# A change to a kernel

A Trainium2 kernel in raw Bass. Each change is traced through the code before it is run; then its result is given, and at the end why.

## The inputs

From the reference program:

~~~python
kernel_name = 'mk_cond_seq_d2_seqx_r2_607cf9'
~~~

The reference program's inputs, by name, type and shape:

~~~text
x: float32 [4, 1024, 512]
cond_256: float32 [4, 128]
L0_cond_norm_w: float32 [512, 128]
L0_cond_up_w: float32 [4096, 512]
L0_cond_down_w: float32 [512, 2048]
L1_cond_Wd: float32 [128, 512]
L1_cond_bd: float32 [128]
L1_cond_Wu: float32 [512, 128]
L1_cond_bu: float32 [512]
L1_cond_Wdd: float32 [65536, 128]
L1_cond_bdd: float32 [65536]
L1_cond_Wdu: float32 [65536, 128]
L1_cond_bdu: float32 [65536]
~~~

## The kernel

This version passes the check below. Parts that the changes do not touch are left out, as marked.

~~~python
from contextlib import ExitStack
import concourse.bass as bass
from concourse import mybir
F32 = mybir.dt.float32
F16 = mybir.dt.float16
BF16 = mybir.dt.bfloat16
F8 = mybir.dt.float8e4
I32 = mybir.dt.int32
ALU = mybir.AluOpType
ACT = mybir.ActivationFunctionType
AX = mybir.AxisListType
P = 128
ROUND = 1.5 * 2.0 ** 23
# ... lines 14 to 19 stand in the diff
    C = cond.shape[1]
    FF = down_w.shape[1]
    BN = Wd.shape[0]
    N = NB * L
    CH = 512
    NCH = N // CH
    TT = CH // P
    KD = D // P
    FT = FF // P
    HB = C // 32
    GROUPS = 16
    UNITS, NAT, NATT = 128, 3, 5
    assert C == P and BN == P and D == CH and L == 2 * CH and NB == 4 and FT == 16 and TT == 4 and KD == 4
    xt = x.rearrange("b l d -> (b l) d")
    ot = out.rearrange("b l d -> (b l) d")
    x1_dram = nc.dram_tensor("x1_scratch", (N, D), F32, kind="Internal").ap()
    delta_dram = nc.dram_tensor("delta_scratch", (GROUPS, P, 512), F32, kind="Internal").ap()
    delta_of = delta_dram.rearrange("g (t q b) (y k m) -> y b (g t) k q m", t=4, q=8, b=NB, y=2, k=2)
    def rows(ap, c):
        return ap[bass.ds(c * CH, CH), :].rearrange("(t p) d -> p t d", p=P)
    with ExitStack() as ctx:
        def sb(name, shape, dt):
            return ctx.enter_context(nc.sbuf_tensor(name, shape, dt))
        def sem(name):
            return ctx.enter_context(nc.semaphore(name))
        w_hi_reg = sb("w_hi", [P, KD * FF], F32)
        w_lo_reg = sb("w_lo", [P, KD * FF], F32)
        w_hi = w_hi_reg[:, :].bitcast(F16).rearrange("p (k f) -> p k f", k=KD)
        w_lo = w_lo_reg[:, :].bitcast(F16).rearrange("p (k f) -> p k f", k=KD)
        wqT = sb("wqT", [P, FT, D], F8)
        base_wd = sb("base_wd", [P, KD * BN], F32)
        base_wu = sb("base_wu", [P, D], F32)
# ... lines 52 to 56 left out
        xh = x_halves[:, :, 0]
        xl = x_halves[:, :, 1]
        xn = sb("xn", [P, TT, D], F32)
        xn_lo = xn[:, :, :].bitcast(F16)[:, :, 0:D]
        xn_hi = sb("xn_hi", [P, TT, D], F16)
        sc_row = sb("sc_row", [P, D], F32)
        xr = sb("xr", [P, 2, D], F32)
# ... lines 64 to 70 left out
        bu_bc = sb("bu_bc", [P, D], F32)
        identf = sb("identf", [P, P], F32)
        identb = sb("identb", [P, P], BF16)
        ones = sb("ones", [P, P], F32)
        cond_rows = sb("cond_rows", [NB, C], F32)
        condT = sb("condT", [P, NB], F32)
        cond4 = sb("cond4", [P, HB, NB], F32)
        cond_diag = sb("cond_diag", [P, HB, 32], F32)
        sc = sb("sc", [P, KD, NB], F32)
        sc_now = sb("sc_now", [P, KD], F32)
        sc_abs = sb("sc_abs", [P, KD, NB], F32)
        absmax = sb("absmax", [P, 1], F32)
        allmax = sb("allmax", [P, 1], F32)
        max_diag = sb("max_diag", [1, 1], F32)
# ... lines 85 to 91 stand in the diff
        winv = sb("winv", [P, 2 * FT], F32)
        ss = sb("ss", [P, TT], F32)
        rstd = sb("rstd", [P, TT], F32)
        mhalf = sb("mhalf", [P, TT], F32)
# ... lines 96 to 104 left out
        bank = [ctx.enter_context(nc.psum_tensor(f"bank{i}", [P, 512], F32)) for i in range(8)]
        GATE, VAL = [bank[0], bank[1]], [bank[2], bank[3]]
        Y, HY, TA, TB = bank[4:8]
        def upn(jj, i):
            o = (jj % 3) * 1024 + i * 512
            return qreg[:, o:o + 512]
# ... lines 111 to 115 left out
        def down_rows(dt):
            o = (4, 8, 12, 8)[dt]
            return h[:, o:o + 4, :].rearrange("p a b -> p (a b)")
        base = [s_bc[:, :], xr[:, 0, :], piece(0), piece(1)]
# ... lines 120 to 126 stand in the diff
        down_T = w_lo_reg[:, 0:2 * CH].rearrange("p (a t) -> p a t", a=2)
        delta_d = delta_reg[:, 0:2, :].rearrange("p s e -> p (s e)").rearrange("p (b d) -> p b d", b=NB)
        delta_u = delta_reg[:, 2:4, :].rearrange("p s e -> p (s e)").rearrange("p (k b n) -> p k b n", k=KD, b=NB)
        wd_all = delta_reg[:, 4:6, :].rearrange("p s e -> p (s e)").rearrange("p (b c) -> p b c", b=NB)
        wu_all = delta_reg[:, 6:8, :].rearrange("p s e -> p (s e)").rearrange("p (b d) -> p b d", b=NB)
        x1_bank = [GATE[0], VAL[0], GATE[1], VAL[1]]
        up_bank = [HY, TB, Y, TB]
        down_bank = [TA, HY] + [TA] * (NCH - 2)
        cond_rep = xr[0:NB, 0, :]
        ident_ready, consts_ready = sem("ident_ready"), sem("consts_ready")
        small_in, base_in, cond_in = sem("small_in"), sem("base_in"), sem("cond_in")
        setup_pe, setup_act, setup_dve = (sem(n) for n in ("setup_pe", "setup_act", "setup_dve"))
        max_turned, max_found, max_spread = sem("max_turned"), sem("max_found"), sem("max_spread")
# ... lines 140 to 146 stand in the diff
        piece_in = [sem(f"piece_in{i}") for i in range(2)]
        piece_biased, piece_quant, mean_step, base_done = (sem(n) for n in (
# ... lines 149 to 154 stand in the diff
            "gate_full", "val_full", "gelu_done", "h_done", "abs_done", "max_done"))
        absrun_turned, max_read, scale_step, s_turned, s_bc_done = (sem(n) for n in (
            "absrun_turned", "max_read", "scale_step", "s_turned", "s_bc_done"))
        h_scaled, q_done = sem("h_scaled"), sem("q_done")
        nat_turned, delta_mm, stage_full, stage_free = (sem(n) for n in (
            "nat_turned", "delta_mm", "stage_full", "stage_free"))
        delta_back, delta_turned, layers_ready = (sem(n) for n in ("delta_back", "delta_turned", "layers_ready"))
        xr_in = [sem(f"xr_in{i}") for i in range(2)]
        xr_last = [sem(f"xr_last{t}") for t in range(TT)]
        x1_out = [sem(f"x1_out{i}") for i in range(2)]
        y_full, y_done = sem("y_full"), sem("y_done")
        bu_in, bd_in = sem("bu_in"), sem("bd_in")
        x1_in = [sem(f"x1_in{i}") for i in range(2)]
        x1_turned, x1T_done = sem("x1_turned"), sem("x1T_done")
        round_added, q_done_act = sem("round_added"), sem("q_done_act")
        x1_biased, down_full, relu_done, up_full, up_done = (sem(n) for n in (
            "x1_biased", "down_full", "relu_done", "up_full", "up_done"))
        out_done = [sem(f"out_done{i}") for i in range(2)]
# ... lines 173 to 212 left out
        def _(sp):
            def load_x(c):
                if c == 1:
                    sp.wait_ge(ta_full, KD)
                else:
                    sp.wait_ge(x_turned, 32 * TT * (c - 1))
                sp.dma_start(xn[:, :, :], rows(xt, c)).then_inc(x_in, 16)
            def turn_x(n, t):
                cols = slice(t * P, (t + 1) * P)
                sp.wait_ge(x_hi_done, KD + TT * (n - 1) + t + 1)
                sp.dma_start(xh[:, n % 2, :, cols], xn_hi[:, t, :], transpose=True).then_inc(x_turned, 16)
                sp.wait_ge(x_lo_done, TT * (n - 1) + t + 1)
                sp.dma_start(xl[:, n % 2, :, cols], xn_lo[:, t, :], transpose=True).then_inc(x_turned, 16)
            def load_up(jj):
                if jj >= 3:
                    sp.wait_ge(w_turned, 2 * (jj - 2))
                for i in range(2):
                    r = (jj + FT * i) * P
                    sp.dma_start(upn(jj, i), up_w[r:r + P, :]).then_inc(upn_in[jj % 3], 16)
# ... lines 232 to 235 left out
            def load_pieces(i):
                for p in (2 * i, 2 * i + 1):
                    if i == 0 and p == 0:
                        sp.wait_ge(ta_full, TA_BASE + 2)
# ... lines 240 to 280 left out
            def store_out(c, par):
                sp.wait_ge(up_done, TT * (c + 1))
                sp.dma_start(rows(ot, c), out_buf[:, par, :, :]).then_inc(out_done[par], 16)
            def run(c, par, b):
                first, last = is_first(c), b is None
                for j in range(FT):
# ... lines 287 to 293 left out
                    if last and j == 4:
                        sp.wait_ge(x_turned, 32 * TT * c)
                        load_x1(0, 0)
                        sp.wait_ge(val_full, FT * c)
# ... lines 298 to 324 left out
            for t in range(TT):
                sp.dma_start(xn[:, t, :], xt[t * P:(t + 1) * P, :]).then_inc(x0_in[t], 16)
# ... lines 327 to 332 left out
            sp.dma_start(base[1], bdd.rearrange("(n d) -> n d", d=D)).then_inc(base_in, 16)
# ... lines 334 to 342 left out
            sp.dma_start(bu_bc[:, :], bu.rearrange("(a d) -> a d", a=1).to_broadcast([P, D])).then_inc(bu_in, 16)
# ... lines 344 to 364 left out
            for par in range(2):
                sp.wait_ge(out_done[par], 16 * (NCH // 2 + (TT - 1) * par))
        @block.gpsimd
        def _(pool):
            pool.memset(identf[:, :], 0.0).then_inc(ident_ready, 1)
            pool.memset(identb[:, :], 0.0).then_inc(ident_ready, 1)
            pool.wait_ge(ident_ready, 2)
            for m in (identf, identb):
                pool.affine_select(out=m[:, :], in_=m[:, :], compare_op=ALU.not_equal, fill=1.0, base=0,
                                   pattern=[[-1, P]], channel_multiplier=1).then_inc(ident_ready, 1)
            pool.memset(stage[:, :], 0.0).then_inc(stage_free, 16)
            pool.memset(ones[:, :], 1.0).then_inc(consts_ready, 1)
            pool.memset(mhalf[:, :], -0.5).then_inc(consts_ready, 1)
# ... lines 378 to 389 stand in the diff
            for c in range(NCH):
                par = c % 2
                pool.wait_ge(x1_turned, KD * (c + 1))
                if c >= 2:
                    pool.wait_ge(out_done[par], 16 * (c // 2))
                for t in range(TT):
                    pool.tensor_tensor(out_buf[:, par, t, :], x1_buf[par][:, t, :], bu_bc[:, :],
                                       ALU.add).then_inc(x1_biased, 1)
        @block.scalar
        def _(act):
            def square_x(n, par, t):
                if is_first(n):
# ... lines 402 to 408 stand in the diff
                    act.wait_ge(sc_copied, 1)
# ... lines 410 to 423 stand in the diff
                for i in range(2):
                    m = 2 * jj + i
# ... lines 426 to 433 stand in the diff
                                   w_bank(jj)[i][:, :].rearrange("p (k f) -> p k f", k=KD), ACT.Copy).then_inc(w_hi_done, 1)
            def copy_pieces(i):
                dt, f0 = i // 2, 8 * (i % 2)
                act.wait_ge(ta_full, TA_PIECE + i + 1)
                act.activation(wqT[:, f0:f0 + 8, dt * P:(dt + 1) * P],
                               TA[:, :].bitcast(BF16).rearrange("p (f d) -> p f d", f=8), ACT.Copy, saturate=False).then_inc(ta_freed, 1)
            def round_pair(c, k0):
                for k in (k0, k0 + 1):
                    act.wait_ge(h_scaled, FT * c + k + 1)
                    act.activation(h[:, k, :], h[:, k, :], ACT.Copy, bias=ROUND).then_inc(round_added, 1)
                for k in (k0, k0 + 1):
                    act.wait_ge(round_added, FT * c + k + 1)
                    act.activation(q[:, k, :], h[:, k, :], ACT.Copy, bias=-ROUND).then_inc(q_done, 1)
            def copy_scales(c):
                act.wait_ge(s_turned, c + 1)
                act.activation(s_bc[:, :], TB[:, :], ACT.Copy).then_inc(s_bc_done, 1)
            def read_sums(m):
                act.wait_ge(delta_mm, m + 2)
                act.wait_ge(stage_free, 16 * (m // 2 + 1))
                act.activation(stage[:, :], HY[:, :], ACT.Copy).then_inc(stage_full, 1)
            def run(c, par, b):
                first, last = is_first(c), b is None
                for j in range(FT):
# ... lines 457 to 463 stand in the diff
                                   scale=desc[:, 2 * j + 1:2 * j + 2]).then_inc(gelu_done, 1)
                    if first and j + 2 < FT:
                        w_hi_half(j + 2)
                    if first and j + 3 < FT:
# ... lines 468 to 474 left out
                    if not last:
                        for t in squares_in(c, j):
                            square_x(c + 1, 1 - par, t)
# ... lines 478 to 481 left out
                    if first and 7 <= j < 15:
                        for p in (2 * (j - 7), 2 * (j - 7) + 1):
# ... lines 484 to 486 left out
                            act.activation(piece(p), piece(p), ACT.Copy, scale=wtot[:, 2:3], bias=ROUND).then_inc(piece_biased, 1)
                    if first and j >= 8:
                        copy_pieces(j - 8)
                    if first and j < 6:
                        for m in {4: (4, 5), 5: (6, 7)}.get(j, (j,)):
                            act.wait_ge(rows_in[m // 2], 16)
                            half = down_rows(m // 2)[:, FF // 2 * (m % 2):FF // 2 * (m % 2 + 1)]
                            act.activation(half, half, ACT.Abs, accum_out=wabs[:, m:m + 1]).then_inc(rows_summed, 1)
                    for m in batch_at(c, j):
                        if m % 2 == 1:
                            read_sums(m)
            act.wait_ge(ident_ready, 3)
# ... lines 499 to 511 stand in the diff
            def copy_x1(c, par, slices=range(KD)):
                if not (c < 2) and 0 in slices:
                    act.wait_ge(down_full, c - 1)
                for k in slices:
                    act.wait_ge(x1_turned, KD * c + k + 1)
                    act.activation(x1T[:, par, k, :], x1_bank[k][:, :], ACT.Copy).then_inc(x1T_done, 1)
            def relu_down(c, par):
# ... lines 519 to 521 left out
                act.activation(down_T[:, par, :], down_bank[c][:, :], ACT.Relu, bias=bdc[:, 0:1]).then_inc(relu_done, 1)
            def round_tiles(m0, m1):
                for m in range(m0, m1):
                    k = 2 * m + 1
                    act.wait_ge(h_scaled, FT * (NCH - 1) + k + 1)
                    act.activation(h[:, k, :], h[:, k, :], ACT.Copy, bias=ROUND).then_inc(round_added, 1)
                    act.wait_ge(round_added, FT * (NCH - 1) + m + 1)
                    act.activation(q[:, k, :], h[:, k, :], ACT.Copy, bias=-ROUND).then_inc(q_done_act, 1)
# ... lines 530 to 543 left out
                    copy_x1(c + 1, (c + 1) % 2)
        @block.vector
        def _(dve):
# ... lines 547 to 578 stand in the diff
                    dve.wait_ge(sc_copied, 1)
                dve.wait_ge(x_hi_done, k + 1)
                dve.scalar_tensor_tensor(xl[:, 0, k, :], x_bank(k)[:, :], sc_now[:, k:k + 1], xh[:, 0, k, :],
# ... lines 582 to 588 stand in the diff
            def x_lower(n, t):
                dve.wait_ge(x_hi_done, KD + TT * (n - 1) + t + 1)
                dve.tensor_tensor(xn_lo[:, t, :], xn[:, t, :], xn_hi[:, t, :], ALU.subtract).then_inc(x_lo_done, 1)
            def finish_max(c):
# ... lines 593 to 599 left out
                dve.tensor_scalar(s4[:, :], rs[:, :], 127.0, None, ALU.mult).then_inc(scale_step, 1)
                dve.tensor_scalar(fy[:, :], mc[:, :], wtot[:, 3:4], None, ALU.mult).then_inc(scale_step, 1)
            def quantise(c, k0):
                if k0 == 0:
                    dve.wait_ge(s_bc_done, c + 1)
                for k in (k0, k0 + 1):
                    dve.tensor_tensor(h[:, k, :], h[:, k, :], s_bc[:, :], ALU.mult).then_inc(h_scaled, 1)
            def quant_pieces(i):
# ... lines 608 to 610 left out
                if i > 0:
                    dve.wait_ge(ta_full, TA_PIECE + i)
# ... lines 613 to 631 left out
            def layer_of_batch(b):
                dve.wait_ge(delta_turned, 2 * b + 1)
                dve.scalar_tensor_tensor(wd_all[:, b, :], HY[:, :], DELTA_SCALE, base_wd[:, :],
                                         ALU.mult, ALU.add).then_inc(layers_ready, 1)
                dve.wait_ge(delta_turned, 2 * b + 2)
                dve.scalar_tensor_tensor(wu_all[:, b, :], TB[:, :], DELTA_SCALE, base_wu[:, :],
                                         ALU.mult, ALU.add).then_inc(layers_ready, 1)
            def residual(c, t, bank):
# ... lines 640 to 646 left out
                dve.scalar_tensor_tensor(rows, bank[:, :], fy[:, t:t + 1], rows,
                                         ALU.mult, ALU.add).then_inc(y_done, 1)
# ... lines 649 to 651 left out
            def run(c, par, b):
                first, last = is_first(c), b is None
                for j in range(FT):
# ... lines 655 to 662 left out
                    if not first and 10 <= j < 10 + TT:
                        residual(c - 1, j - 10, Y)
                    if j > 0:
# ... lines 666 to 672 stand in the diff
                        dve.tensor_copy(base_wd[:, :], TA[:, :]).then_inc(ta_freed, 1)
                    if first and j == 3:
                        dve.wait_ge(ta_full, TA_BASE + 2)
                        dve.tensor_copy(base_wu[:, :], TA[:, :]).then_inc(ta_freed, 1)
                    if first and j == 7:
                        dve.wait_ge(ta_full, TA_MEAN + 1)
                        dve.tensor_scalar(wtot[:, 1:2], TA[:, 0:1], 1.0 / (D * FF), 1e-5, ALU.mult,
                                          ALU.max).then_inc(ta_freed, 1)
                        dve.wait_ge(ta_freed, TA_MEAN + 1)
                        dve.reciprocal(wtot[:, 2:3], wtot[:, 1:2]).then_inc(mean_step, 1)
                        dve.tensor_scalar(wtot[:, 3:4], wtot[:, 1:2], 1.0 / 127.0, None, ALU.mult).then_inc(mean_step, 1)
# ... lines 684 to 698 stand in the diff
                    if first and j == 0:
                        dve.wait_ge(base_in, 64)
                        for i in (0, 2):
                            dve.scalar_tensor_tensor(base[i], base[i + 1], DELTA_SCALE, base[i], ALU.mult, ALU.add).then_inc(base_done, 1)
# ... lines 703 to 707 left out
                    if not last:
                        if j == mean_slot(c):
                            mean_square(c + 1)
# ... lines 711 to 715 left out
            dve.tensor_copy(cond_rep.rearrange("b (a r c) -> b a r c", a=HB, r=4),
                            cond_rows[:, :].rearrange("b (a c) -> b a c", a=HB).unsqueeze(2).to_broadcast([NB, HB, 4, 32])
                            ).then_inc(cond_spread, 1)
# ... lines 719 to 728 stand in the diff
            dve.wait_ge(setup_dve, 1)
# ... lines 730 to 772 stand in the diff
                    dve.wait_ge(up_full, TT * c + t + 1)
                    dve.wait_ge(x1_biased, TT * c + t + 1)
                    o = out_buf[:, par, t, :]
                    dve.tensor_tensor(o, up_bank[t][:, :], o, ALU.add).then_inc(up_done, 1)
            def quantise_last(k0):
                c = NCH - 1
                for k in (k0, k0 + 1):
                    dve.tensor_tensor(h[:, k, :], h[:, k, :], s_bc[:, :], ALU.mult).then_inc(h_scaled, 1)
                dve.wait_ge(h_scaled, FT * c + k0 + 1)
                dve.tensor_scalar(q[:, k0, :], h[:, k0, :], ROUND, ROUND, ALU.add, ALU.subtract).then_inc(q_done, 1)
# ... lines 783 to 790 left out
            residual(NCH - 1, 3, x1_bank[3])
            add_up(1, 1)
            for c in range(2, NCH):
# ... lines 794 to 805 stand in the diff
                        pe.wait_ge(w_lo_done, m - 1)
                    for k in range(KD):
                        mm = pe.transpose(w_bank(jj)[i][:, k * P:(k + 1) * P], upn(jj, i)[:, k * P:(k + 1) * P], identf[:, :])
                    mm.then_inc(w_turned, 1)
            def spread_row(b):
                pe.wait_ge(ta_freed, ta_row(b))
                for k in range(KD):
                    mm = pe.transpose(TA[:, k * P:(k + 1) * P], sc[:, k, b:b + 1].to_broadcast([P, P]), identf[:, :])
                mm.then_inc(ta_full, 1)
            def turn_pieces(i):
                pe.wait_ge(piece_quant, 4 * i + 4)
                pe.wait_ge(ta_freed, TA_PIECE + i)
                for p in (2 * i, 2 * i + 1):
                    for a in range(4):
# ... lines 820 to 834 stand in the diff
                    pe.wait_ge(stage_full, m // 2 + 1)
                cols = slice(256 * (m % 2), 256 * (m % 2) + 256)
                for a in range(HB):
                    for t in range(4):
                        mm = pe.matmul(HY[32 * t:32 * t + 32, cols], cond_diag[:, a, :], natT[:, (4 * m + t) % NATT, :, a, :],
                                       start=(a == 0), stop=(a == HB - 1))
                mm.then_inc(delta_mm, 1)
            def turn_deltas(b):
                if b == 0:
                    pe.wait_ge(delta_back, 16 * NB * (2 + KD))
# ... lines 845 to 848 left out
                for k in range(KD):
                    mm = pe.transpose(HY[:, k * P:(k + 1) * P], delta_d[:, b, k * P:(k + 1) * P], identf[:, :])
                mm.then_inc(delta_turned, 1)
                if b > 0:
                    pe.wait_ge(layers_ready, 2 * b)
                for k in range(KD):
                    mm = pe.transpose(TB[:, k * P:(k + 1) * P], delta_u[:, k, b, :], identf[:, :])
                mm.then_inc(delta_turned, 1)
            def turn_absrun(c):
                pe.wait_ge(max_done, FT * (c + 1))
                if c == NCH - 1:
                    pe.wait_ge(layers_ready, 2 * NB)
                for t in range(TT):
                    mm = pe.transpose(TB[:, t * P:(t + 1) * P], absrun[:, t * P:(t + 1) * P], identf[:, :])
                mm.then_inc(absrun_turned, 1)
            def spread_scales(c):
                pe.wait_ge(scale_step, 4 * c + 3)
                for t in range(TT):
                    mm = pe.transpose(TB[:, t * P:(t + 1) * P], s4[:, t:t + 1].to_broadcast([P, P]), identf[:, :])
                mm.then_inc(s_turned, 1)
            def down_products(c, t):
                if t == 0:
                    pe.wait_ge(ta_freed, TA0)
# ... lines 872 to 874 left out
                for f in range(FT):
                    mm = pe.matmul(Y[:, :], q[:, f, t * P:(t + 1) * P], wqT[:, f, :], start=(f == 0), stop=(f == FT - 1))
                mm.then_inc(y_full, 1)
            def last_down_products():
                for f in range(FT):
# ... lines 880 to 883 left out
                    for t in range(TT):
                        mm = pe.matmul(x1_bank[t][:, :], q[:, f, t * P:(t + 1) * P], wqT[:, f, :], start=(f == 0), stop=(f == FT - 1))
                        if f == FT - 1:
                            mm.then_inc(y_full, 1)
            def run(c, par, b):
                first, last = is_first(c), b is None
                if not first:
                    pe.wait_ge(x_turned, 32 * TT * c)
# ... lines 892 to 902 stand in the diff
                        delta_products(m)
                    if last and 10 <= j < 14:
                        turn_deltas(j - 10)
                    if first and j in (2, 3):
                        if j == 2:
                            pe.wait_ge(base_done, 2)
                        pe.wait_ge(ta_freed, TA_BASE + j - 2)
# ... lines 910 to 917 stand in the diff
                        pe.wait_ge(mean_step, 1)
                        pe.wait_ge(ta_freed, TA_MEAN)
                        pe.matmul(TA[:, 0:1], ones[:, :], wtot[:, 0:1], start=True, stop=True).then_inc(ta_full, 1)
                    if not (first and j < 2):
                        pe.wait_ge(h_done, n - 1)
                    up_products(par, j, VAL[j % 2], val_full)
                    if not first and j == 0:
                        spread_scales(c - 1)
                    if row_in(c, j):
                        spread_row(b)
                    if first and j >= 8:
# ... lines 929 to 945 stand in the diff
            mm.then_inc(setup_pe, 1)
            keep_busy(6)
            pe.wait_ge(setup_act, 1)
            pe.wait_ge(cond_copied, 2)
# ... lines 950 to 970 stand in the diff
                    pe.wait_ge(x1_in[par], 16 * (b + 1))
                for k in slices:
                    if c == 2:
# ... lines 974 to 978 left out
                    for t in range(TT):
                        mm = pe.transpose(x1_bank[k][:, t * P:(t + 1) * P], x1_buf[par][:, t, k * P:(k + 1) * P], identf[:, :])
                    mm.then_inc(x1_turned, 1)
            def down_layer(c, b, par):
# ... lines 983 to 986 left out
                for k in range(KD):
                    mm = pe.matmul(down_bank[c][:, :], wd_all[:, b, k * BN:(k + 1) * BN], x1T[:, par, k, :], start=(k == 0), stop=(k == KD - 1))
                mm.then_inc(down_full, 1)
            def up_layer(c, b, par):
                pe.wait_ge(relu_done, c + 1)
                for t in range(TT):
# ... lines 993 to 998 left out
                    pe.matmul(up_bank[t][:, :], down_T[:, par, t * P:(t + 1) * P],
# ... lines 1000 to 1036 left out
~~~

## The check

Each version is built for the chip and then run in the instruction-level simulator with its race detector on. The run must end, and the outputs must be finite and agree with the reference within bounds. A version can fail by a data race, a semaphore race, a deadlock, NaN or inf, wrong values, a read of memory that it has not written, or a refusal by the build. The simulator fills memory that was never written with NaN and refuses most reads of bytes that still belong to an earlier tile. The race detector takes semaphore waits and drains, with what follows from them, as order. Queue order serves between TensorE's matmuls and transposes, except in the row-tile case below; on another engine it does not order a compute instruction's write after an earlier compute instruction's read, whatever the distance. It also counts as data races, when nothing orders them, two engines on one PSUM bank and 32-partition quadrant, reads included; two matmuls from different row tiles of one tiling mode into one bank and quadrant; and two Pool instructions in which different Q7 cores both read or both write the same 16 partitions, the cores being counted from each operand's start partition. A wait on an engine's compute instruction covers its earlier compute instructions. Most reads of SBUF or PSUM bytes last written under another tensor's name are refused, padding included.

## Change 1, to the kernel above

~~~diff
--- before.py
+++ after.py
@@ -14,6 +14,8 @@
 DELTA_SCALE = 0.1
 EPS = 1e-6
 X_BITS = 9
+EXPONENT = 0x7F800000
+ONE_EXPONENT = 2.0 ** 23
 W_BITS = 14
 def conditioned_block(nc, x, cond, norm_w, up_w, down_w, Wd, bd, Wu, bu, Wdd, bdd, Wdu, bdu, out):
     NB, L, D = x.shape
@@ -85,7 +87,6 @@
         max_row = sb("max_row", [1, 1], F32)
         pow2 = sb("pow2", [P, 1], F32)
         inv2 = sb("inv2", [P, 1], F32)
-        exps = sb("exps", [P, 1], I32)
         desc = sb("desc", [P, 2 * FT], F32)
         wss = sb("wss", [P, 2 * FT], F32)
         wexp = sb("wexp", [P, 2 * FT], I32)
@@ -120,7 +121,7 @@
         def w_bank(jj):
             return (GATE[1], VAL[1]) if jj == 1 else (Y, TB)
         def x_bank(k):
-            return (GATE[0], TA, VAL[0], HY)[k]
+            return (GATE[1], TA, VAL[0], HY)[k]
         x1_buf = [xn, x_split[:, 0, :].rearrange("p (t d) -> p t d", t=TT)]
         x1T = w_hi_reg[:, 0:2 * KD * CH].rearrange("p (a k t) -> p a k t", a=2, k=KD)
         out_buf = w_hi_reg[:, 2 * KD * CH:].rearrange("p (a t d) -> p a t d", a=2, t=TT)
@@ -140,7 +141,7 @@
         desc_done, cond_spread, cond_turned, cond_copied, cond_ready, sc_copied = (sem(n) for n in ("desc_done", "cond_spread", "cond_turned", "cond_copied", "cond_ready", "sc_copied"))
         nat_in = [sem(f"nat_in{t}") for t in range(NAT)]
         upn_in = [sem(f"upn_in{i}") for i in range(3)]
-        w_squared, w_expd, w_scaled, w_turned = sem("w_squared"), sem("w_expd"), sem("w_scaled"), sem("w_turned")
+        w_squared, w_expd, w_scaled, w1_scaled, w_turned = sem("w_squared"), sem("w_expd"), sem("w_scaled"), sem("w1_scaled"), sem("w_turned")
         w_hi_done, w_lo_done = sem("w_hi_done"), sem("w_lo_done")
         rows_in = [sem(f"rows_in{i}") for i in range(4)]
         rows_summed = sem("rows_summed")
@@ -149,6 +150,7 @@
             "piece_biased", "piece_quant", "mean_step", "base_done"))
         x0_in = [sem(f"x0_in{t}") for t in range(TT)]
         x_in, x_squared, ms_done, x_rstd, x_scaled = sem("x_in"), sem("x_squared"), sem("ms_done"), sem("x_rstd"), sem("x_scaled")
+        x2_squared, x2_scaled = sem("x2_squared"), sem("x2_scaled")
         ta_full, ta_freed, x_hi_done, x_lo_done, x_turned = (sem(n) for n in (
             "ta_full", "ta_freed", "x_hi_done", "x_lo_done", "x_turned"))
         gate_full, val_full, gelu_done, h_done, abs_done, max_done = (sem(n) for n in (
@@ -378,12 +380,15 @@
             pool.memset(cond_diag[:, :, :], 0.0).then_inc(consts_ready, 1)
             pool.wait_ge(consts_ready, 3)
             def norm_x(n):
-                pool.wait_ge(ms_done, n + 1)
+                pool.wait_ge(ms_done, n + 2)
                 pool.tensor_tensor(rstd[:, :], ss[:, :], mhalf[:, :], ALU.pow).then_inc(x_rstd, 1)
             def run(c, par, b):
                 if b is not None:
                     norm_x(c + 1)
-            norm_x(0)
+            for i in range(2):
+                two = slice(2 * i, 2 * i + 2)
+                pool.wait_ge(ms_done, i + 1)
+                pool.tensor_tensor(rstd[:, two], ss[:, two], mhalf[:, two], ALU.pow).then_inc(x_rstd, 1)
             chunks(run)
             pool.wait_ge(bu_in, 16)
             pool.wait_ge(h_scaled, FT * NCH)
@@ -402,7 +407,7 @@
                     act.wait_ge(x0_in[t], 16)
                 elif t == 0:
                     act.wait_ge(x_in, 16 * n)
-                    act.wait_ge(x_rstd, n)
+                    act.wait_ge(x_rstd, n + 1)
                 act.activation(xl[:, par, t, :].bitcast(BF16), xn[:, t, :], ACT.Square, accum_out=ss[:, t:t + 1]).then_inc(x_squared, 1)
             def x_hi_first(k):
                 if k == 0:
@@ -410,14 +415,14 @@
                 act.wait_ge(ta_full, k + 1)
                 act.activation(xh[:, 0, k, :], x_bank(k)[:, :], ACT.Copy, scale=sc_now[:, k:k + 1]).then_inc(x_hi_done, 1)
             def x_high(n, t):
-                act.wait_ge(x_scaled, TT * n + t + 1)
+                act.wait_ge(x_scaled, TT * n + t)
                 if t == 0 and n > 1:
                     act.wait_ge(x_turned, 32 * TT * (n - 1))
                 act.activation(xn_hi[:, t, :], xn[:, t, :], ACT.Copy).then_inc(x_hi_done, 1)
             def copy_row(b):
                 act.wait_ge(ta_full, ta_row(b) + 1)
                 if b > 0:
-                    act.wait_ge(x_scaled, TT * 2 * b)
+                    act.wait_ge(x_scaled, TT * 2 * b - 1)
                 act.activation(sc_row[:, :], TA[:, :], ACT.Copy).then_inc(ta_freed, 1)
             def w_square(jj):
                 act.wait_ge(upn_in[jj % 3], 32 * (jj // 3 + 1))
@@ -426,8 +431,8 @@
                     if m > 0:
                         act.wait_ge(w_squared, m)
                     act.activation(xr[:, 1, :], upn(jj, i), ACT.Square, accum_out=wss[:, m:m + 1]).then_inc(w_squared, 1)
-            def w_hi_half(jj):
-                for i in range(2):
+            def w_hi_half(jj, halves=range(2)):
+                for i in halves:
                     m, ft = 2 * jj + i, jj + FT * i
                     act.wait_ge(w_turned, m + 1)
                     act.activation(w_hi[:, :, ft * P:(ft + 1) * P],
@@ -457,7 +462,7 @@
                     n = FT * c + j
                     act.wait_ge(gate_full, n + 1)
                     if first:
-                        act.wait_ge(desc_done, max(1, j - 1))
+                        act.wait_ge(desc_done, max(1, j))
                     if not (first and j < 2):
                         act.wait_ge(max_done, n - 1)
                     act.activation(g[:, j % 2, :], GATE[j % 2][:, :], ACT.Gelu,
@@ -499,13 +504,20 @@
             act.activation(unused[:, :], identf[:, 0:1], ACT.Gelu).then_inc(stage_full, 1)
             act.wait_ge(setup_pe, 1)
             act.activation(g[:, 1, :], GATE[0][:, :], ACT.Copy).then_inc(setup_act, 1)
-            for t in range(TT - 2):
+            for t in (0, 1, 3):
                 square_x(0, 0, t)
             w_square(0)
+            act.wait_ge(x_rstd, 2)
+            act.activation(xn[:, 2, :], xn[:, 2, :], ACT.Copy, scale=rstd[:, 2:3]).then_inc(x2_scaled, 1)
             w_square(1)
-            w_hi_half(0)
-            for k in range(KD):
+            x_hi_first(0)
+            w_hi_half(0, (0,))
+            for k in range(1, KD):
                 x_hi_first(k)
+            w_hi_half(0, (1,))
+            for i in range(2):
+                act.wait_ge(w_expd, 6)
+                act.activation(upn(1, i), upn(1, i), ACT.Copy, scale=winv[:, 2 + i:3 + i]).then_inc(w1_scaled, 1)
             w_square(2)
             w_hi_half(1)
             chunks(run)
@@ -547,32 +559,29 @@
             def w_exponents(jj):
                 a, b = 2 * jj, 2 * jj + 2
                 dve.wait_ge(w_squared, 2 * jj + 2)
-                dve.tensor_scalar(wexp[:, a:b], wss[:, a:b].bitcast(I32), 24, None,
-                                  ALU.logical_shift_right).then_inc(w_expd, 1)
-                dve.wait_ge(w_expd, 5 * jj + 1)
-                dve.tensor_scalar(winv[:, a:b].bitcast(I32), wexp[:, a:b], -1.0, 190.0 + W_BITS,
+                dve.tensor_scalar(wexp[:, a:b], wss[:, a:b].bitcast(I32), 24, 23,
+                                  ALU.logical_shift_right, ALU.logical_shift_left).then_inc(w_expd, 1)
+                dve.wait_ge(w_expd, 3 * jj + 1)
+                dve.tensor_scalar(winv[:, a:b].bitcast(I32), wexp[:, a:b], -1.0, (190.0 + W_BITS) * ONE_EXPONENT,
                                   ALU.mult, ALU.add).then_inc(w_expd, 1)
-                dve.tensor_scalar(desc[:, a:b].bitcast(I32), wexp[:, a:b], 1.0, 64.0 - W_BITS,
+                dve.tensor_scalar(desc[:, a:b].bitcast(I32), wexp[:, a:b], 1.0, (64.0 - W_BITS) * ONE_EXPONENT,
                                   ALU.mult, ALU.add).then_inc(w_expd, 1)
-                dve.wait_ge(w_expd, 5 * jj + 3)
-                dve.tensor_scalar(winv[:, a:b].bitcast(I32), winv[:, a:b].bitcast(I32), 23, None,
-                                  ALU.logical_shift_left).then_inc(w_expd, 1)
-                dve.tensor_scalar(desc[:, a:b].bitcast(I32), desc[:, a:b].bitcast(I32), 23, None,
-                                  ALU.logical_shift_left).then_inc(w_expd, 1)
-                dve.wait_ge(w_expd, 5 * jj + 5)
-            def w_scale(jj):
-                for i in range(2):
+                dve.wait_ge(w_expd, 3 * jj + 3)
+            def w_scale(jj, halves=range(2)):
+                for i in halves:
                     m = 2 * jj + i
                     dve.tensor_scalar(upn(jj, i), upn(jj, i), winv[:, m:m + 1], None, ALU.mult).then_inc(w_scaled, 1)
-            def w_lo_half(jj):
-                for i in range(2):
+            def scale_descales(a, b):
+                dve.tensor_scalar(desc[:, a:b], desc[:, a:b], pow2[:, 0:1], 2.0 ** -X_BITS, ALU.mult, ALU.mult).then_inc(desc_done, 1)
+            def w_lo_half(jj, halves=range(2)):
+                for i in halves:
                     m, ft = 2 * jj + i, jj + FT * i
                     cols = slice(ft * P, (ft + 1) * P)
                     dve.wait_ge(w_hi_done, m + 1)
                     dve.tensor_tensor(w_lo[:, :, cols], w_bank(jj)[i][:, :].rearrange("p (k f) -> p k f", k=KD),
                                       w_hi[:, :, cols], ALU.subtract).then_inc(w_lo_done, 1)
             def mean_square(n):
-                dve.wait_ge(x_squared, TT * (n + 1))
+                dve.wait_ge(x_squared, TT * (n + 1) - 1)
                 dve.tensor_scalar(ss[:, :], ss[:, :], 1.0 / D, EPS, ALU.mult, ALU.add).then_inc(ms_done, 1)
             def x_lo_first(k):
                 if k == 0:
@@ -582,7 +591,7 @@
                                          ALU.mult, ALU.subtract).then_inc(ta_freed, 1)
             def scale_x(n, t, b):
                 if t == 0:
-                    dve.wait_ge(x_rstd, n + 1)
+                    dve.wait_ge(x_rstd, n + 2)
                     dve.wait_ge(ta_freed, ta_row(b) + 1)
                 dve.scalar_tensor_tensor(xn[:, t, :], xn[:, t, :], rstd[:, t:t + 1], sc_row[:, :],
                                          ALU.mult, ALU.mult).then_inc(x_scaled, 1)
@@ -666,7 +675,7 @@
                         turn_units(c, j)
                     if last and 11 <= j < 15:
                         layer_of_batch(j - 11)
-                    if first and j + 2 < FT:
+                    if first and 1 <= j < FT - 2:
                         w_lo_half(j + 2)
                     if first and j == 2:
                         dve.wait_ge(ta_full, TA_BASE + 1)
@@ -684,15 +693,16 @@
                     dve.wait_ge(gelu_done, n + 1)
                     dve.wait_ge(val_full, n + 1)
                     if first:
-                        dve.wait_ge(desc_done, max(1, j - 1))
+                        dve.wait_ge(desc_done, max(1, j))
                     else:
                         dve.wait_ge(q_done, FT * (c - 1) + j + 1)
                     dve.scalar_tensor_tensor(h[:, j, :], VAL[j % 2][:, :], desc[:, 2 * j:2 * j + 1], g[:, j % 2, :],
                                              ALU.mult, ALU.mult).then_inc(h_done, 1)
+                    if first and j == 0:
+                        w_lo_half(2)
                     if first and j + 3 < FT:
                         w_exponents(j + 3)
-                        dve.tensor_scalar(desc[:, 2 * j + 6:2 * j + 8], desc[:, 2 * j + 6:2 * j + 8],
-                                          pow2[:, 0:1], 2.0 ** -X_BITS, ALU.mult, ALU.mult).then_inc(desc_done, 1)
+                        scale_descales(2 * j + 6, 2 * j + 8)
                         w_scale(j + 3)
                     if j == FT - 1:
                         absolute_max(c, j)
@@ -719,10 +729,16 @@
             dve.wait_ge(cond_turned, 1)
             dve.tensor_copy(condT[:, :], VAL[0][:, 0:NB]).then_inc(cond_copied, 1)
             dve.tensor_copy(cond4[:, :, :], VAL[0][:, NB:NB + HB * NB].rearrange("p (a b) -> p a b", a=HB)).then_inc(cond_copied, 1)
-            for t in range(TT - 2, TT):
-                dve.wait_ge(x0_in[t], 16)
-                dve.scalar_tensor_tensor(xl[:, 0, t, :].bitcast(BF16), xn[:, t, :], 1.0, xn[:, t, :], ALU.mult, ALU.mult,
-                                         accum_out=ss[:, t:t + 1]).then_inc(x_squared, 1)
+            dve.wait_ge(consts_ready, 3)
+            dve.wait_ge(cond_copied, 2)
+            for r in range(4):
+                q4 = slice(32 * r, 32 * r + 32)
+                dve.tensor_copy(cond_diag[q4, :, NB * r:NB * r + NB], cond4[q4, :, :]).then_inc(cond_ready, 1)
+            dve.wait_ge(x0_in[2], 16)
+            dve.scalar_tensor_tensor(xl[:, 0, 2, :].bitcast(BF16), xn[:, 2, :], 1.0, xn[:, 2, :], ALU.mult, ALU.mult,
+                                     accum_out=ss[:, 2:3]).then_inc(x2_squared, 1)
+            dve.wait_ge(x_squared, 2)
+            dve.tensor_scalar(ss[:, 0:2], ss[:, 0:2], 1.0 / D, EPS, ALU.mult, ALU.add).then_inc(ms_done, 1)
             dve.wait_ge(setup_pe, 2)
             dve.tensor_scalar(sc[:, :, :], GATE[1][:, 0:KD * NB].rearrange("p (k b) -> p k b", k=KD), 1.0, None,
                               ALU.add).then_inc(setup_dve, 1)
@@ -730,43 +746,41 @@
             dve.scalar_tensor_tensor(sc_abs[:, :, :], sc[:, :, :], -1.0, sc[:, :, :], ALU.mult, ALU.max).then_inc(setup_dve, 1)
             dve.wait_ge(setup_dve, 2)
             dve.tensor_reduce(absmax[:, 0:1], sc_abs[:, :, :].rearrange("p k b -> p (k b)"), AX.X, ALU.max).then_inc(setup_dve, 1)
-            mean_square(0)
+            dve.wait_ge(x_squared, 3)
+            dve.wait_ge(x2_squared, 1)
+            dve.tensor_scalar(ss[:, 2:4], ss[:, 2:4], 1.0 / D, EPS, ALU.mult, ALU.add).then_inc(ms_done, 1)
+            dve.wait_ge(x_rstd, 1)
+            for t in range(2):
+                dve.tensor_scalar(xn[:, t, :], xn[:, t, :], rstd[:, t:t + 1], None, ALU.mult).then_inc(x_scaled, 1)
             dve.wait_ge(max_turned, 1)
             dve.tensor_reduce(max_row[:, :], VAL[1][0:1, 0:P], AX.X, ALU.max).then_inc(max_found, 1)
             dve.wait_ge(max_found, 1)
             dve.tensor_scalar(max_diag[:, :], identf[0:1, 0:1], max_row[:, 0:1], None, ALU.mult).then_inc(max_found, 1)
-            dve.wait_ge(x_rstd, 1)
-            for t in range(TT):
-                dve.tensor_scalar(xn[:, t, :], xn[:, t, :], rstd[:, t:t + 1], None, ALU.mult).then_inc(x_scaled, 1)
+            dve.wait_ge(x_rstd, 2)
+            dve.tensor_scalar(xn[:, 3, :], xn[:, 3, :], rstd[:, 3:4], None, ALU.mult).then_inc(x_scaled, 1)
             w_exponents(0)
-            w_scale(0)
+            w_scale(0, (0,))
             dve.wait_ge(max_spread, 1)
             dve.tensor_scalar(allmax[:, :], VAL[1][:, P:P + 1], 2.0 ** -100, 2.0 ** 126, ALU.max, ALU.min).then_inc(setup_dve, 1)
             dve.wait_ge(setup_dve, 4)
-            dve.tensor_scalar(exps[:, :], allmax[:, :].bitcast(I32), 23, None, ALU.logical_shift_right).then_inc(setup_dve, 1)
+            dve.tensor_scalar(pow2[:, :].bitcast(I32), allmax[:, :].bitcast(I32), EXPONENT, None, ALU.bitwise_and).then_inc(setup_dve, 1)
             dve.wait_ge(setup_dve, 5)
-            dve.tensor_scalar(inv2[:, :].bitcast(I32), exps[:, :], -1.0, 254.0, ALU.mult, ALU.add).then_inc(setup_dve, 1)
-            dve.tensor_scalar(pow2[:, :].bitcast(I32), exps[:, :], 23, None, ALU.logical_shift_left).then_inc(setup_dve, 1)
+            dve.tensor_scalar(inv2[:, :].bitcast(I32), pow2[:, :].bitcast(I32), -1.0, 254.0 * ONE_EXPONENT, ALU.mult, ALU.add).then_inc(setup_dve, 1)
             dve.wait_ge(setup_dve, 6)
-            dve.tensor_scalar(inv2[:, :].bitcast(I32), inv2[:, :].bitcast(I32), 23, None, ALU.logical_shift_left).then_inc(setup_dve, 1)
-            dve.wait_ge(setup_dve, 8)
+            dve.tensor_scalar(sc_now[:, :], sc[:, :, 0], inv2[:, 0:1], 2.0 ** X_BITS, ALU.mult, ALU.mult).then_inc(sc_copied, 1)
+            w_exponents(1)
+            w_scale(0, (1,))
+            x_lo_first(0)
+            w_lo_half(0, (0,))
+            for k in range(1, KD):
+                x_lo_first(k)
+            w_lo_half(0, (1,))
+            scale_descales(0, 4)
             dve.tensor_scalar(sc[:, :, :], sc[:, :, :], inv2[:, 0:1], 2.0 ** X_BITS, ALU.mult, ALU.mult).then_inc(setup_dve, 1)
-            dve.wait_ge(setup_dve, 9)
-            dve.tensor_copy(sc_now[:, :], sc[:, :, 0]).then_inc(sc_copied, 1)
-            w_lo_half(0)
-            for k in range(KD):
-                x_lo_first(k)
-            w_exponents(1)
-            w_scale(1)
             w_exponents(2)
-            dve.tensor_scalar(desc[:, 0:6], desc[:, 0:6], pow2[:, 0:1], 2.0 ** -X_BITS, ALU.mult, ALU.mult).then_inc(desc_done, 1)
             w_scale(2)
+            scale_descales(4, 6)
             w_lo_half(1)
-            dve.wait_ge(consts_ready, 3)
-            dve.wait_ge(cond_copied, 2)
-            for r in range(4):
-                q4 = slice(32 * r, 32 * r + 32)
-                dve.tensor_copy(cond_diag[q4, :, NB * r:NB * r + NB], cond4[q4, :, :]).then_inc(cond_ready, 1)
             chunks(run)
             def add_up(c, par, tiles=range(TT)):
                 for t in tiles:
@@ -794,12 +808,15 @@
                 add_up(c, c % 2)
         @block.tensor
         def _(pe):
-            def turn_w(jj):
-                for i in range(2):
+            def turn_w(jj, halves=range(2)):
+                for i in halves:
                     m = 2 * jj + i
-                    pe.wait_ge(w_scaled, m + 1)
                     if jj == 1:
+                        pe.wait_ge(w1_scaled, i + 1)
+                        pe.wait_ge(ta_freed, 1)
                         pe.wait_ge(setup_dve, 4)
+                    else:
+                        pe.wait_ge(w_scaled, m + 1 - 2 * (jj > 1))
                     if jj == 2:
                         pe.wait_ge(w_lo_done, i + 1)
                     if jj > 2:
@@ -820,15 +837,55 @@
                         o = (4 * (p % 2) + a) * P
                         mm = pe.transpose(TA[:, :].bitcast(BF16)[:, o:o + P], piece_q(p)[:, a * P:(a + 1) * P], identb[:, :])
                 mm.then_inc(ta_full, 1)
-            def up_products(par, ft, bank, done, x_waits=False):
+            def up_products(par, ft, bank, done):
                 cols = slice(ft * P, (ft + 1) * P)
                 for k in range(KD):
-                    if x_waits:
-                        pe.wait_ge(ta_freed, k + 1)
                     pe.matmul(bank[:, :], w_hi[:, k, cols], xh[:, par, k, :], start=(k == 0), stop=False)
                     pe.matmul(bank[:, :], w_hi[:, k, cols], xl[:, par, k, :], start=False, stop=False)
                     mm = pe.matmul(bank[:, :], w_lo[:, k, cols], xh[:, par, k, :], start=False, stop=(k == KD - 1))
                 mm.then_inc(done, 1)
+            def first_products():
+                gate, val = slice(FT * P, (FT + 1) * P), slice(0, P)
+                def high_high(k, cols, bank):
+                    pe.matmul(bank[:, :], w_hi[:, k, cols], xh[:, 0, k, :], start=(k == 0), stop=False)
+                def high_low(k, cols, bank):
+                    return pe.matmul(bank[:, :], w_hi[:, k, cols], xl[:, 0, k, :], start=False, stop=(k == KD - 1))
+                def low_high(k, cols, bank):
+                    pe.matmul(bank[:, :], w_lo[:, k, cols], xh[:, 0, k, :], start=False, stop=False)
+                pe.wait_ge(w_hi_done, 1)
+                pe.wait_ge(x_hi_done, 1)
+                high_high(0, gate, GATE[0])
+                turn_w(0, (1,))
+                pe.wait_ge(ta_freed, 1)
+                high_low(0, gate, GATE[0])
+                pe.wait_ge(x_hi_done, 2)
+                high_high(1, gate, GATE[0])
+                pe.wait_ge(w_lo_done, 1)
+                low_high(0, gate, GATE[0])
+                low_high(1, gate, GATE[0])
+                pe.wait_ge(x_hi_done, 3)
+                high_high(2, gate, GATE[0])
+                low_high(2, gate, GATE[0])
+                pe.wait_ge(ta_freed, 2)
+                high_low(1, gate, GATE[0])
+                pe.wait_ge(x_hi_done, 4)
+                high_high(3, gate, GATE[0])
+                low_high(3, gate, GATE[0])
+                for k in (2, 3):
+                    pe.wait_ge(ta_freed, k + 1)
+                    mm = high_low(k, gate, GATE[0])
+                mm.then_inc(gate_full, 1)
+                pe.wait_ge(w_hi_done, 2)
+                for k in range(KD):
+                    high_high(k, val, VAL[0])
+                turn_w(1)
+                pe.wait_ge(w_lo_done, 2)
+                for k in range(KD):
+                    low_high(k, val, VAL[0])
+                for k in range(KD):
+                    mm = high_low(k, val, VAL[0])
+                mm.then_inc(val_full, 1)
+                turn_w(2)
             def delta_products(m):
                 pe.wait_ge(nat_turned, 4 * m + 4)
                 if m % 2 == 0:
@@ -892,11 +949,14 @@
                     pe.wait_ge(h_done, FT * c - 1)
                 for j in range(FT):
                     n = FT * c + j
+                    if first and j == 0:
+                        first_products()
+                        continue
                     if first:
                         pe.wait_ge(w_lo_done, 2 * j + 2)
                     if not (first and j < 2):
                         pe.wait_ge(gelu_done, n - 1)
-                    up_products(par, FT + j, GATE[j % 2], gate_full, first and j == 0)
+                    up_products(par, FT + j, GATE[j % 2], gate_full)
                     if not first and j == 0:
                         turn_absrun(c - 1)
                     for m in batch_at(c, j):
@@ -910,8 +970,6 @@
                         for k in range(KD):
                             mm = pe.transpose(TA[:, k * P:(k + 1) * P], base[2 * (j - 2)][:, k * P:(k + 1) * P], identf[:, :])
                         mm.then_inc(ta_full, 1)
-                    if first and j == 0:
-                        turn_w(1)
                     if first and j + 2 < FT:
                         turn_w(j + 2)
                     if first and j == 7:
@@ -929,17 +987,18 @@
                         turn_pieces(j - 8)
                     if not first and 9 <= j < 9 + TT:
                         down_products(c - 1, j - 9)
-            def keep_busy(count):
+            def keep_busy(count, bank=Y):
                 for _ in range(count):
-                    pe.matmul(Y[:, 0:P], identb[:, :], identb[:, :], start=True, stop=True)
+                    pe.matmul(bank[:, 0:P], identb[:, :], identb[:, :], start=True, stop=True)
             pe.wait_ge(ident_ready, 4)
+            keep_busy(8)
             pe.wait_ge(cond_in, 16)
             pe.wait_ge(cond_spread, 1)
             pe.transpose(VAL[0][:, 0:NB], cond_rows[:, :], identf[0:NB, 0:NB]).then_inc(delta_mm, 1)
             for a in range(HB):
                 mm = pe.transpose(VAL[0][:, NB * (a + 1):NB * (a + 2)], cond_rep[:, a * P:(a + 1) * P], identf[0:NB, 0:NB])
             mm.then_inc(cond_turned, 1)
-            keep_busy(5)
+            keep_busy(4)
             pe.wait_ge(small_in, 16)
             for k in range(KD):
                 mm = pe.transpose(GATE[0][:, k * P:(k + 1) * P], g[:, 0, k * P:(k + 1) * P], identf[:, :])
@@ -950,21 +1009,28 @@
             for k in range(KD):
                 mm = pe.matmul(GATE[1][:, k * NB:(k + 1) * NB], g[:, 1, k * P:(k + 1) * P], condT[:, :], start=True, stop=True)
             mm.then_inc(setup_pe, 1)
-            keep_busy(6)
+            keep_busy(9)
             pe.wait_ge(setup_dve, 3)
             pe.wait_ge(consts_ready, 3)
             pe.matmul(VAL[1][0:1, 0:P], absmax[:, :], identf[:, :], start=True, stop=True).then_inc(max_turned, 1)
-            keep_busy(6)
+            keep_busy(4)
+            for t in range(2):
+                pe.wait_ge(x_scaled, t + 1)
+                for k in range(KD):
+                    pe.transpose(x_bank(k)[:, t * P:(t + 1) * P], xn[:, t, k * P:(k + 1) * P], identf[:, :])
             pe.wait_ge(max_found, 2)
             pe.matmul(VAL[1][:, P:P + 1], ones[0:1, :], max_diag[:, :], start=True, stop=True).then_inc(max_spread, 1)
-            keep_busy(10)
-            for t in range(TT):
-                pe.wait_ge(x_scaled, t + 1)
-                for k in range(KD):
+            keep_busy(4)
+            pe.wait_ge(x_scaled, 3)
+            pe.wait_ge(x2_scaled, 1)
+            for k in range(KD):
+                for t in (2, 3):
                     mm = pe.transpose(x_bank(k)[:, t * P:(t + 1) * P], xn[:, t, k * P:(k + 1) * P], identf[:, :])
-                    if t == TT - 1:
-                        mm.then_inc(ta_full, 1)
-            turn_w(0)
+                mm.then_inc(ta_full, 1)
+            keep_busy(4)
+            turn_w(0, (0,))
+            pe.wait_ge(setup_dve, 4)
+            keep_busy(16, VAL[1])
             chunks(run)
             def turn_x1(c, b, par, slices=range(KD)):
                 if 0 in slices:
~~~

### Trace

1. Diff in order:
   - constants EXPONENT and ONE_EXPONENT; `exps` removed.
   - `x_bank(0)` moves from GATE[0] to GATE[1].
   - new semaphores w1_scaled, x2_squared, x2_scaled.
   - Pool: rstd in two halves, ms_done counts shifted by one.
   - ACT: x_rstd and x_scaled counts, `halves` in `w_hi_half`, desc_done bound, new setup order.
   - DVE: `w_exponents` in three steps, `halves` in `w_scale` and `w_lo_half`, x_squared and x_rstd counts, `scale_descales`, w_lo_half(2) moved, setup reordered, cond_diag copies earlier.
   - PE: `turn_w` by halves with new waits, `first_products`, `continue` at j = 0, `keep_busy(count, bank)`, split x transposes.

2. Is the arithmetic of `w_exponents` still exact? `wexp` is now (E>>1)<<23. Then -1.0 times it plus 204·2^23, and 1.0 times it plus 50·2^23, are small multiples of 2^23. fp32 holds them exactly and they stay under 2^31. `pow2` masks the exponent field by `bitwise_and`, a raw-bit operation, and `inv2` is (254-E)·2^23, exact too. Closed.

3. Do the ms_done and x_rstd counts agree? DVE posts ms_done 1 for ss[:,0:2] after x_squared 2, and 2 for ss[:,2:4] after x_squared 3 and x2_squared 1. Pool posts x_rstd 1 and 2. For n=1, `mean_square` waits x_squared 7 = 3+4, gives ms_done 3, `norm_x(1)` waits 3, and `scale_x` waits x_rstd 3. At n=1 `square_x` waits x_rstd 2. All agree.

4. x_scaled is 3 for chunk 0 (t = 0, 1, 3). `x_high(1,0)` waits 4 and `copy_row(1)` waits 7; both match 3+4 per later chunk. ACT scales xn[:,2,:] in place after x_rstd 2, which follows DVE's read of that row through x2_squared and ms_done 2. Closed.

5. Could ACT's in-place scale of upn(1,i) overtake its own squares? `act.wait_ge(w_expd, 6)` needs `w_exponents(1)`, which waits w_squared 4. The order is closed by those waits rather than by the queue.

6. Is `sc` overwritten while sc_now still reads it? `x_lo_first(0)` waits sc_copied 1 before the later in-place write of `sc`. The scaled `sc` must also precede any `spread_row`: chunk 0 does that only at j ≥ 1, after w_lo_done 4, which DVE posts later than the `sc` write. The lines defining row_in and ta_row are left out; at the printed places this holds.

7. PSUM in setup. GATE[1] holds the sc products, read by DVE before x_scaled 1 lets PE transpose into it. PE's next use in turn_w(1) waits ta_freed 1, and w1_scaled covers ACT's read. VAL[1] has setup_dve 4 before `keep_busy(16, VAL[1])`. VAL[0] was copied by DVE before x_scaled 1, and in `first_products` ta_freed 4 precedes the val group. Y is not touched by the VAL[1] dummies while ACT reads it. No collision shows.

8. Does the start deadlock? PE gets x_scaled 3 and x2_scaled 1, posts ta_full 1..4, then turn_w(0,(0,)) after w_scaled 1. ACT does x_hi_first(0), then w_hi_half(0,(0,)), w_hi_done 1. PE passes both waits, issues its first product, then turn_w(0,(1,)) after w_scaled 2, so w_turned reaches 2. DVE passes w_hi_done 1, then x_lo_first(1..3). ACT reaches w_hi_done 2, w_expd 6, w1_scaled 2. turn_w(2) waits w_scaled 3 and 4, matching the omitted jj=1 increments. No cycle.

9. Which weight columns does the first product read? `first_products` has `gate, val = slice(FT * P, (FT + 1) * P), slice(0, P)`, so gate is columns 2048:2176, ft = 16. Its opening lines are `pe.wait_ge(w_hi_done, 1)`, `pe.wait_ge(x_hi_done, 1)`, `high_high(0, gate, GATE[0])`. The writer has `m, ft = 2 * jj + i, jj + FT * i`. For jj=0, i=0 it writes ft = 0, columns 0:128, the val block, and posts w_hi_done 1. The gate block is i=1, written by w_hi_half(0,(1,)), w_hi_done 2.

10. Could the gate block be written sooner by another route? That ACT half waits `w_turned` m+1 = 2. Count 2 comes from `turn_w(0, (1,))`, which PE issues after `high_high(0, gate, GATE[0])`. The write of w_hi[:, :, 2048:2176] therefore always follows the first matmul's read. The printed lines hold no earlier writer of w_hi; x1T and out_buf alias that register only in the second phase. The view is 4 × 4096 F16, so the columns exist but hold only the NaN fill.

11. Might the roles be swapped consistently elsewhere, making i=0 the gate? The general path calls `up_products(par, FT + j, GATE[j % 2], gate_full)`, the gelu scale is `desc[:, 2 * j + 1:2 * j + 2]`, and `load_up` fetches rows (jj+FT·i)·P. Gate is i=1 throughout, so the wait count belongs to the wrong half.

12. What follows: `high_high(1..3, gate)` come after turn_w(0,(1,)) with only x_hi_done waits. ACT's write, started by w_turned 2, is unordered with them. ACT issues x_hi_first(3) before that half, so x_hi_done 4 does not cover it. `low_high(0, gate)` waits w_lo_done 1, again the val half, while w_lo's gate half comes from DVE after w_hi_done 2. These are data races.

13. Remaining places: the val group waits w_hi_done 2 and w_lo_done 2, right for columns 0:128. Each group has one start and ends at high_low(3). desc_done 1 covers desc[:,0:4], and max(1, j) covers later pairs.

14. Forecast: the earliest fault, certain on every schedule, is the first gate matmul reading w_hi columns 2048:2176 that nothing has written; its own later increment releases the writer. The races on the next gate products are met after it, and the NaN is its consequence. A never-written read is expected, with a race report as the nearest alternative.

Verdict before the run: it reads memory that it has not written, or goes out of bounds (chance of passing: 3 in 100).

### Result

The version read memory that it had not written, or went out of bounds.

~~~text
RuntimeError: Attempt to read data for sbuf tensor w_hi (id: 6) accessed memory that's uninitialized
~~~

## Trying a fix

Step 9 found this fault: the uninitialized w_hi in the message is columns 2048:2176, while w_hi_done 1 covers 0:128. The repair must begin with the val group; VAL[0] then has to be free, so x slice 2 moves to GATE[0]. That also mends the w_lo_done slip.

~~~diff
--- before.py
+++ after.py
@@ -122,5 +122,5 @@
             return (GATE[1], VAL[1]) if jj == 1 else (Y, TB)
         def x_bank(k):
-            return (GATE[1], TA, VAL[0], HY)[k]
+            return (GATE[1], TA, GATE[0], HY)[k]
         x1_buf = [xn, x_split[:, 0, :].rearrange("p (t d) -> p t d", t=TT)]
         x1T = w_hi_reg[:, 0:2 * KD * CH].rearrange("p (a k t) -> p a k t", a=2, k=KD)
@@ -855,35 +855,35 @@
                 pe.wait_ge(w_hi_done, 1)
                 pe.wait_ge(x_hi_done, 1)
-                high_high(0, gate, GATE[0])
+                high_high(0, val, VAL[0])
                 turn_w(0, (1,))
                 pe.wait_ge(ta_freed, 1)
-                high_low(0, gate, GATE[0])
+                high_low(0, val, VAL[0])
                 pe.wait_ge(x_hi_done, 2)
-                high_high(1, gate, GATE[0])
+                high_high(1, val, VAL[0])
                 pe.wait_ge(w_lo_done, 1)
-                low_high(0, gate, GATE[0])
-                low_high(1, gate, GATE[0])
+                low_high(0, val, VAL[0])
+                low_high(1, val, VAL[0])
                 pe.wait_ge(x_hi_done, 3)
-                high_high(2, gate, GATE[0])
-                low_high(2, gate, GATE[0])
+                high_high(2, val, VAL[0])
+                low_high(2, val, VAL[0])
                 pe.wait_ge(ta_freed, 2)
-                high_low(1, gate, GATE[0])
+                high_low(1, val, VAL[0])
                 pe.wait_ge(x_hi_done, 4)
-                high_high(3, gate, GATE[0])
-                low_high(3, gate, GATE[0])
+                high_high(3, val, VAL[0])
+                low_high(3, val, VAL[0])
                 for k in (2, 3):
                     pe.wait_ge(ta_freed, k + 1)
-                    mm = high_low(k, gate, GATE[0])
-                mm.then_inc(gate_full, 1)
+                    mm = high_low(k, val, VAL[0])
+                mm.then_inc(val_full, 1)
                 pe.wait_ge(w_hi_done, 2)
                 for k in range(KD):
-                    high_high(k, val, VAL[0])
+                    high_high(k, gate, GATE[0])
                 turn_w(1)
                 pe.wait_ge(w_lo_done, 2)
                 for k in range(KD):
-                    low_high(k, val, VAL[0])
+                    low_high(k, gate, GATE[0])
                 for k in range(KD):
-                    mm = high_low(k, val, VAL[0])
-                mm.then_inc(val_full, 1)
+                    mm = high_low(k, gate, GATE[0])
+                mm.then_inc(gate_full, 1)
                 turn_w(2)
             def delta_products(m):
~~~

Counts 1 now guard reads of columns 0:128, and counts 2 guard the gate columns. VAL[0] is free after cond_copied 2, GATE[0] after setup_act 1, and ta_freed 4 precedes the gate group there. Both groups still post one count each, and gelu waits only for gate_full, so no cycle appears. The remaining risk is a second fault in the reordered setup or in a left-out line, which weighs little. Chance of passing: 86 in 100.

The patched version passed the check.

The run confirms that counts 1 suffice once the value group goes first, and that moving x slice 2 to GATE[0] brings no collision; the patched version was not run on a chip. The patch cures the fault. It gives up the gate-first order: `gate_full` 1 is now posted after both groups, so the first gelu cannot overlap the value products. The try says that gelu waits only for `gate_full`; in the first chunk it also waits for `desc_done`, whose count 1, the one that the first gelu needs, DVE posts without waiting for either group to end, so still no cycle appears. The try also says that the repair must begin with the value group. That is one repair: issuing `turn_w(0, (1,))` first and letting the gate products wait for `w_hi_done` 2 and `w_lo_done` 2 would cover the gate columns too (not run). The message names only `w_hi`; the columns come from step 9.

## Why change 1 failed

A wait for a semaphore count covers the work whose increments make up that count, and what is ordered before that work; it does not cover a block that the same engine writes afterwards. The rule comes from the code, where each half posts its own increment. Before the change, `pe.wait_ge(w_lo_done, 2 * j + 2)` was 2 at j = 0 and covered both halves.

A chip would be harmed too (not run): by the code, the matmul would take whatever bytes SBUF holds as weights.

The trace in hindsight. The forecast was right. Step 9 found the wrong half behind count 1, and step 10 showed that its writer is released only after the read.

Step 12 is false in "with only x_hi_done waits". `pe.wait_ge(ta_freed, 1)` also precedes `high_high(1, gate, GATE[0])`, `pe.wait_ge(w_lo_done, 1)` precedes `high_high(2, gate, GATE[0])`, and `pe.wait_ge(ta_freed, 2)` precedes `high_high(3, gate, GATE[0])`. None of these covers `w_hi_done` 2, so the races it names stand, not run. The patched version does not have them: its gate products follow counts 2 of `w_hi_done` and `w_lo_done`.

Step 7 describes the failing version. In the patched version `ta_freed` 4 precedes the gate group, and the value group opens in VAL[0], which then holds no x slice.

Step 6 leans on left-out definitions of `row_in` and `ta_row`. The pass of the patched version agrees with the closures in steps 2 to 6 and 8 as far as the check goes.

To carry over. When a change replaces a wait for both halves by a wait for the first, work out which columns the producer's first increment covers and compare them with the columns that the first consumer reads. Check also whether the missing half's writer is released only by something the consumer issues later.
